# First full version of a two-layer pre-norm graph-attention kernel in raw Bass: constant setup, then per-batch looped layers on four engines

A Trainium2 kernel in raw Bass, reviewed for correctness before it was run.

## The reference

~~~python
import numpy as np
import jax
import jax.numpy as jnp
def _softmax(x, axis=-1):
    return jax.nn.softmax(x, axis=axis)
def _gelu(x):
    return jax.nn.gelu(x, approximate=True)
def _silu(x):
    return jax.nn.silu(x)
def _sigmoid(x):
    return jax.nn.sigmoid(x)
def _layernorm(x, axis=-1, eps=1e-5):
    m = jnp.mean(x, axis=axis, keepdims=True)
    v = jnp.var(x, axis=axis, keepdims=True)
    return (x - m) / jnp.sqrt(v + eps)
def _scatter_add(tgt, idx, src, axis=0):
    return tgt.at[idx].add(src)
def _segment_sum(src, seg, n):
    return jax.ops.segment_sum(src, seg, n)
kernel_name = 'mk_adj_preln_d2_adj_256_c91f43'
def setup_inputs(seed: int = 0):
    np.random.seed(seed)
    _w = jnp.asarray
    def _rec_inputs():
        import jax
        import jax.numpy as jnp
        _gk = jax.random.key(seed)
        x = -0.0002928 + 1 * jax.random.normal(jax.random.fold_in(_gk, 1), (16, 1024, 256), jnp.float32)
        _w = (1.0 + jnp.arange(1024, dtype=jnp.float32)) ** -0.5
        _w = _w / _w.mean()
        _pij = jnp.clip(0.03125 * _w[:, None] * _w[None, :], 0.0, 1.0)
        _a = jax.random.uniform(jax.random.fold_in(_gk, 2), (16, 1024, 1024)) < _pij
        adj = _a.astype(jnp.int32)
        return x, adj
    x, adj = _rec_inputs()
    def _L0_gnn_setup():
        import jax, jax.numpy as jnp
        import numpy as np
        LEAKY_SLOPE = 0.2
        NEG_INF = -9000000000000000.0
        def _edge_scores(h, a_k):
            e = jnp.einsum('bid,bjd->bij', h * a_k[:, 0], h)
            return jax.nn.leaky_relu(e, negative_slope=LEAKY_SLOPE)
        key = jax.random.key(seed)
        k1, k2, k3, k4, k5, k6 = jax.random.split(key, 6)
        B, N, D = (32, 512, 256)
        hidden = jax.random.normal(k1, (B, N, D), dtype=jnp.float32)
        adj = jax.random.randint(k2, (B, N, N), 0, 5, dtype=jnp.int32)
        a_0 = jax.random.normal(k3, (D, 1), dtype=jnp.float32)
        a_1 = jax.random.normal(k4, (D, 1), dtype=jnp.float32)
        a_2 = jax.random.normal(k5, (D, 1), dtype=jnp.float32)
        a_3 = jax.random.normal(k6, (D, 1), dtype=jnp.float32)
        return {'hidden': hidden, 'adj': adj, 'a_0': a_0, 'a_1': a_1, 'a_2': a_2, 'a_3': a_3}
    _L0_gnn_all = _L0_gnn_setup()
    _L0_gnn_in = {k: v for k, v in _L0_gnn_all.items() if k in ('a_0', 'a_1', 'a_2', 'a_3', )}
    del _L0_gnn_all
    def _L1_gnn_setup():
        import jax, jax.numpy as jnp
        import numpy as np
        B, N, D = (8, 1024, 256)
        H, HO = (4, 64)
        T = 5
        NEG = -1000000000.0
        EPS = 1e-06
        key = jax.random.key(seed)
        ks = jax.random.split(key, 6)
        nodes_embed = jax.random.normal(ks[0], (B, N, D), dtype=jnp.float32)
        node_adj = jax.random.randint(ks[1], (B, N, N), 0, T + 1)
        W = jax.random.normal(ks[2], (H, D, HO), dtype=jnp.float32) * (1.0 / np.sqrt(D))
        a_src = jax.random.normal(ks[3], (H, T, HO), dtype=jnp.float32) * 0.1
        a_dst = jax.random.normal(ks[4], (H, T, HO), dtype=jnp.float32) * 0.1
        bias = jnp.zeros((H, HO), dtype=jnp.float32)
        ln_gamma = jnp.ones((H, HO), dtype=jnp.float32)
        ln_beta = jnp.zeros((H, HO), dtype=jnp.float32)
        return {'nodes_embed': nodes_embed, 'node_adj': node_adj, 'W': W, 'a_src': a_src, 'a_dst': a_dst, 'bias': bias, 'ln_gamma': ln_gamma, 'ln_beta': ln_beta}
    _L1_gnn_all = _L1_gnn_setup()
    _L1_gnn_in = {k: v for k, v in _L1_gnn_all.items() if k in ('W', 'a_src', 'a_dst', 'bias', 'ln_gamma', 'ln_beta', )}
    del _L1_gnn_all
    return {
        "x": x,
        "adj": adj,
        "L0_gnn_a_0": _L0_gnn_in["a_0"],
        "L0_gnn_a_1": _L0_gnn_in["a_1"],
        "L0_gnn_a_2": _L0_gnn_in["a_2"],
        "L0_gnn_a_3": _L0_gnn_in["a_3"],
        "L1_gnn_W": _L1_gnn_in["W"],
        "L1_gnn_a_src": _L1_gnn_in["a_src"],
        "L1_gnn_a_dst": _L1_gnn_in["a_dst"],
        "L1_gnn_bias": _L1_gnn_in["bias"],
        "L1_gnn_ln_gamma": _L1_gnn_in["ln_gamma"],
        "L1_gnn_ln_beta": _L1_gnn_in["ln_beta"],
    }
def reference(x, adj, L0_gnn_a_0, L0_gnn_a_1, L0_gnn_a_2, L0_gnn_a_3, L1_gnn_W, L1_gnn_a_src, L1_gnn_a_dst, L1_gnn_bias, L1_gnn_ln_gamma, L1_gnn_ln_beta):
    import jax
    import jax.numpy as jnp
    def _L0_gnn_ref(hidden, adj, a_0, a_1, a_2, a_3):
        import jax, jax.numpy as jnp
        import numpy as np
        LEAKY_SLOPE = 0.2
        NEG_INF = -9000000000000000.0
        def _edge_scores(h, a_k):
            e = jnp.einsum('bid,bjd->bij', h * a_k[:, 0], h)
            return jax.nn.leaky_relu(e, negative_slope=LEAKY_SLOPE)
        h = hidden
        e_0 = _edge_scores(h, a_0)
        e_1 = _edge_scores(h, a_1)
        e_2 = _edge_scores(h, a_2)
        e_3 = _edge_scores(h, a_3)
        scores = jnp.where(adj == 1, e_0, NEG_INF)
        scores = jnp.where(adj == 2, e_1, scores)
        scores = jnp.where(adj == 3, e_2, scores)
        scores = jnp.where(adj == 4, e_3, scores)
        alpha = jax.nn.softmax(scores, axis=-1)
        return jnp.einsum('bij,bjd->bid', alpha, h)
    def _L1_gnn_ref(nodes_embed, node_adj, W, a_src, a_dst, bias, ln_gamma, ln_beta):
        import jax, jax.numpy as jnp
        import numpy as np
        B, N, D = (8, 1024, 256)
        H, HO = (4, 64)
        T = 5
        NEG = -1000000000.0
        EPS = 1e-06
        h = jnp.einsum('bnd,hde->bhne', nodes_embed, W)
        e_src = jnp.einsum('bhne,hte->bhtn', h, a_src)
        e_dst = jnp.einsum('bhne,hte->bhtn', h, a_dst)
        n_types = a_src.shape[1]
        weight = jnp.zeros(h.shape[:2] + (h.shape[2], h.shape[2]), dtype=h.dtype)
        for t in range(n_types):
            mask = (node_adj == t + 1).astype(h.dtype)[:, None]
            weight = weight + mask * (e_src[:, :, t, :, None] + e_dst[:, :, t, None, :])
        weight = jax.nn.leaky_relu(weight, negative_slope=0.01)
        weight = jnp.where(node_adj[:, None] == 0, NEG, weight)
        attention = jax.nn.softmax(weight, axis=-1)
        dst = jnp.einsum('bhij,bhje->bhie', attention, h) + bias[None, :, None, :]
        out = jax.nn.relu(dst) + h
        mu = out.mean(axis=-1, keepdims=True)
        var = out.var(axis=-1, keepdims=True)
        out = (out - mu) / jnp.sqrt(var + EPS) * ln_gamma[None, :, None, :] + ln_beta[None, :, None, :]
        b, hh, n, e = out.shape
        return out.transpose(0, 2, 1, 3).reshape(b, n, hh * e)
    h = jnp.maximum(_layernorm(x, axis=-1), 0.0)
    x = x + _L0_gnn_ref(h, adj, L0_gnn_a_0, L0_gnn_a_1, L0_gnn_a_2, L0_gnn_a_3)
    h = jnp.maximum(_layernorm(x, axis=-1), 0.0)
    x = x + _L1_gnn_ref(h, adj, L1_gnn_W, L1_gnn_a_src, L1_gnn_a_dst, L1_gnn_bias, L1_gnn_ln_gamma, L1_gnn_ln_beta)
    return x
_drawn_inputs = setup_inputs
def setup_inputs(seed=0):
    import zlib
    import numpy as np
    out = dict(_drawn_inputs(seed))
    spreads = {'L1_gnn_bias': (0.0, 0.1), 'L1_gnn_ln_gamma': (1.0, 0.2), 'L1_gnn_ln_beta': (0.0, 0.1)}
    factors = {'L1_gnn_a_src': 11.089}
    for name, (base, spread) in spreads.items():
        noise = np.random.default_rng([zlib.crc32(name.encode()), seed]).standard_normal(out[name].shape)
        drawn = base * np.exp(spread * noise) if base else spread * noise
        out[name] = jnp.asarray(drawn.astype(out[name].dtype))
    for name, factor in factors.items():
        out[name] = (out[name] * factor).astype(out[name].dtype)
    return out
~~~

## The kernel

A first version; none has passed the check yet.

The kernel computes both graph-attention layers with their layer norms and residuals in fp32, looping over 16 batches and 8 row tiles with hand-placed semaphores. A setup block folds the attention vectors into the projection weights and spreads bias, gamma and beta over all partitions. Layer 0 builds masked edge scores from scaled transposed features. Layer 1 broadcasts the destination scores once per batch with a selector matmul, adds the source score as a ScalarE bias, and finishes with a per-head norm before the store.

~~~python
from contextlib import ExitStack
import concourse.bass as bass
from concourse import mybir
ALU = mybir.AluOpType
ACT = mybir.ActivationFunctionType
F32 = mybir.dt.float32
BF16 = mybir.dt.bfloat16
I32 = mybir.dt.int32
U8 = mybir.dt.uint8
AX_X = mybir.AxisListType.X
P = 128
B, N, D = 16, 1024, 256
R = N // P
C = D // P
K0 = 4
H, E, T1 = 4, 64, 5
HT = H * T1
WN = D + 2 * HT
LN_EPS = 1e-5
HEAD_EPS = 1e-6
SLOPE0, SLOPE1 = 0.2, 0.01
NEG0, NEG1 = -9000000000000000.0, -1000000000.0
class Steps:
    def __init__(self, eng, sem, start=0):
        self.eng, self.sem, self.start, self.n = eng, sem, start, 0
    def did(self, ins):
        ins.then_inc(self.sem, 1)
        self.n += 1
    def settle(self):
        self.eng.wait_ge(self.sem, self.start + self.n)
def constants(nc, ctx, ins):
    sb = lambda name, shape, dt: ctx.enter_context(nc.sbuf_tensor(name, shape, dt))
    sem = lambda name: ctx.enter_context(nc.semaphore(name))
    k = {
        "ident": sb("ident", [P, P], F32),
        "aT": sb("aT", [P, C, K0], F32),
        "wa": sb("wa", [P, C, WN], F32),
        "sel": sb("sel", [2 * HT, HT, P], F32),
        "bgb": sb("bgb", [P, 3, D], F32),
        "eps": sb("eps", [P, 2], F32),
    }
    ident, aT, wa, sel, bgb, eps = (k[n] for n in ("ident", "aT", "wa", "sel", "bgb", "eps"))
    with ExitStack() as own:
        tb = lambda name, shape, dt: own.enter_context(nc.sbuf_tensor(name, shape, dt))
        pb = lambda name, shape: own.enter_context(nc.psum_tensor(name, shape, F32))
        sm = lambda name: own.enter_context(nc.semaphore(name))
        attn_rows = tb("attn_rows", [2 * HT, E], F32)
        attn_cols = tb("attn_cols", [E, 2 * HT], F32)
        wT = tb("wT", [E, H, D], F32)
        rows = tb("rows", [1, 3, D], F32)
        ones = tb("ones", [1, P], F32)
        ps_wT = pb("ps_wT", [P, 2, 512])
        ps_wa = pb("ps_wa", [P, C, 2 * HT])
        ps_rows = pb("ps_rows", [P, 2, 512])
        ps_at = pb("ps_at", [P, 512])
        w_in, rows_in, attn_in = sm("w_in"), sm("rows_in"), sm("attn_in")
        filled, ident_ready, turned, turned_out, folded, spread = (
            sm(n) for n in ("filled", "ident_ready", "turned", "turned_out", "folded", "spread"))
        block = own.enter_context(nc.Block())
        @block.sync
        def _(sp):
            for h in range(H):
                sp.dma_start(wa[:, :, h * E:(h + 1) * E],
                             ins["L1_gnn_W"][h].rearrange("(c p) e -> p c e", p=P)).then_inc(w_in, 16)
            for k_, name in enumerate(["L0_gnn_a_0", "L0_gnn_a_1", "L0_gnn_a_2", "L0_gnn_a_3"]):
                sp.dma_start(aT[:, :, k_:k_ + 1],
                             ins[name].rearrange("(c p) o -> p c o", p=P),
                             allow_slow_non_contiguous=True).then_inc(w_in, 16)
            sp.wait_ge(w_in, 16 * (H + K0))
        @block.scalar
        def _(act):
            for i, name in enumerate(["L1_gnn_a_src", "L1_gnn_a_dst"]):
                act.dma_start(attn_rows[i * HT:(i + 1) * HT, :],
                              ins[name].rearrange("h t e -> (h t) e")).then_inc(attn_in, 16)
            for i, name in enumerate(["L1_gnn_bias", "L1_gnn_ln_gamma", "L1_gnn_ln_beta"]):
                act.dma_start(rows[:, i, :], ins[name].rearrange("(o h) e -> o (h e)", o=1)).then_inc(rows_in, 16)
            act.wait_ge(rows_in, 48)
        @block.gpsimd
        def _(pool):
            pool.memset(ident[:], 0.0).then_inc(filled, 1)
            pool.memset(sel[:], 0.0).then_inc(filled, 1)
            pool.memset(ones[:], 1.0).then_inc(filled, 1)
            pool.memset(eps[:, 0:1], LN_EPS).then_inc(filled, 1)
            pool.memset(eps[:, 1:2], HEAD_EPS).then_inc(filled, 1)
            pool.wait_ge(filled, 5)
            pool.affine_select(out=ident[:], in_=ident[:], compare_op=ALU.not_equal, fill=1.0, base=0,
                               pattern=[[-1, P]], channel_multiplier=1).then_inc(ident_ready, 1)
            pool.affine_select(out=sel[:], in_=sel[:], compare_op=ALU.not_equal, fill=1.0, base=-HT,
                               pattern=[[-1, HT], [0, P]], channel_multiplier=1).then_inc(ident_ready, 1)
            pool.wait_ge(ident_ready, 2)
        @block.tensor
        def _(pe):
            pe.wait_ge(ident_ready, 2)
            pe.wait_ge(w_in, 16 * (H + K0))
            pe.wait_ge(attn_in, 32)
            for h in range(H):
                for c in range(C):
                    last = pe.transpose(ps_wT[0:E, h // 2, (h % 2) * D + c * P:(h % 2) * D + (c + 1) * P],
                                        wa[:, c, h * E:(h + 1) * E], ident[:])
            last = pe.transpose(ps_at[0:E, 0:2 * HT], attn_rows[:], ident[0:2 * HT, 0:2 * HT])
            last.then_inc(turned, 1)
            pe.wait_ge(rows_in, 48)
            pe.wait_ge(filled, 5)
            flat = rows[:, :, :].rearrange("p a d -> p (a d)")
            pe.matmul(ps_rows[:, 0, :], ones[:], flat[:, 0:512], start=True, stop=True)
            pe.matmul(ps_rows[:, 1, 0:D], ones[:], flat[:, 512:768], start=True, stop=True).then_inc(spread, 1)
            pe.wait_ge(turned_out, 2)
            for c in range(C):
                for h in range(H):
                    for s in range(2):
                        col = s * HT + h * T1
                        last = pe.matmul(ps_wa[:, c, col:col + T1], wT[:, h, c * P:(c + 1) * P],
                                         attn_cols[:, col:col + T1], start=True, stop=True)
            last.then_inc(folded, 1)
        @block.vector
        def _(dve):
            dve.wait_ge(turned, 1)
            dve.tensor_copy(wT[:].rearrange("p (a b) d -> p a (b d)", a=2), ps_wT[0:E, :, :]).then_inc(turned_out, 1)
            dve.tensor_copy(attn_cols[:], ps_at[0:E, 0:2 * HT]).then_inc(turned_out, 1)
            dve.wait_ge(spread, 1)
            flat = bgb[:].rearrange("p a d -> p (a d)")
            dve.tensor_copy(flat[:, 0:512], ps_rows[:, 0, :])
            dve.tensor_copy(flat[:, 512:768], ps_rows[:, 1, 0:D])
            dve.wait_ge(folded, 1)
            dve.tensor_copy(wa[:, :, D:WN], ps_wa[:])
    return k
def general_path(nc, k, ins, out, flag):
    x, adj = ins["x"], ins["adj"]
    ident, aT, wa, sel, bgb, eps = (k[n] for n in ("ident", "aT", "wa", "sel", "bgb", "eps"))
    with ExitStack() as ctx:
        sb = lambda name, shape, dt: ctx.enter_context(nc.sbuf_tensor("g_" + name, shape, dt))
        pb = lambda name, shape: ctx.enter_context(nc.psum_tensor("g_" + name, shape, F32))
        sem = lambda name: ctx.enter_context(nc.semaphore("g_" + name))
        xs = sb("xs", [P, R, D], F32)
        hs = sb("hs", [P, R, D], F32)
        hT = sb("hT", [P, C, N], F32)
        stats = sb("stats", [P, R, 6], F32)
        mv = sb("mv", [P, R, 2], F32)
        sd = sb("sd", [P, R], F32)
        rstd = sb("rstd", [P, R], F32)
        shift = sb("shift", [P, R], F32)
        adj_t = sb("adj_t", [P, N], I32)
        masks = sb("masks", [P, T1 + 1, N], U8)
        lhs = sb("lhs", [P, K0, C, P], F32)
        S = sb("S", [P, N], F32)
        tmp = sb("tmp", [P, N], F32)
        probs = sb("probs", [P, N], F32)
        pT = sb("pT", [P, R, P], F32)
        neg = sb("neg", [P, N], F32)
        nm = sb("nm", [P, 1], F32)
        rs = sb("rs", [P, 1], F32)
        rinv = sb("rinv", [P, 1], F32)
        hw = sb("hw", [P, R, WN], F32)
        hwt = sb("hwt", [P, WN], F32)
        eT = sb("eT", [2 * HT, N], F32)
        dst = sb("dst", [P, HT, N], F32)
        ot = sb("ot", [P, D], F32)
        hst = sb("hst", [P, H, 6], F32)
        hmv = sb("hmv", [P, H, 2], F32)
        hsd = sb("hsd", [P, H], F32)
        hrs = sb("hrs", [P, H], F32)
        ps_e = pb("ps_e", [P, 4, 512])
        ps_t = pb("ps_t", [P, 2, 512])
        ps_o = pb("ps_o", [P, 512])
        x_in, adj_in, masked = sem("x_in"), sem("adj_in"), sem("masked")
        stats_ready, sd_ready, norm_ready, h_ready = sem("stats_ready"), sem("sd_ready"), sem("norm_ready"), sem("h_ready")
        hT_psum, hT_ready = sem("hT_psum"), sem("hT_ready")
        ln_step, t0_step, t1_step, pre_step, neg_ready = sem("ln_step"), sem("t0_step"), sem("t1_step"), sem("pre_step"), sem("neg_ready")
        lhs_ready, e_ready, e_copied, e_used = sem("lhs_ready"), sem("e_ready"), sem("e_copied"), sem("e_used")
        m_ready, p_ready, pt_psum, pt_ready = sem("m_ready"), sem("p_ready"), sem("pt_psum"), sem("pt_ready")
        o_ready, o_used = sem("o_ready"), sem("o_used")
        proj_ready, proj_used, row_ready, row_used = sem("proj_ready"), sem("proj_used"), sem("row_ready"), sem("row_used")
        src_ready, z_ready, z_used = sem("src_ready"), sem("z_ready"), sem("z_used")
        m1_ready, p1_ready, pt1_psum, pt1_ready, o1_ready, o1_used = (
            sem(n) for n in ("m1_ready", "p1_ready", "pt1_psum", "pt1_ready", "o1_ready", "o1_used"))
        hst_ready, hsd_ready, out_ready, out_stored = sem("hst_ready"), sem("hsd_ready"), sem("out_ready"), sem("out_stored")
        block = ctx.enter_context(nc.Block())
        def guarded(eng, body):
            if flag is None:
                body()
            else:
                need = eng.value_load(flag, min_val=0, max_val=1)
                with eng.If(need > 0):
                    body()
        @block.sync
        def _(sp):
            def body():
                with sp.Fori(0, B) as b:
                    sp.wait_ge(out_stored, b * (16 * R))
                    sp.dma_start(xs[:], x[b, :, :].rearrange("(r p) d -> p r d", p=P)).then_inc(x_in, 16)
                    for layer in range(2):
                        with sp.Fori(0, R) as t:
                            sp.wait_ge(masked, b * (2 * R) + layer * R + t)
                            sp.dma_start(adj_t[:], adj[b, bass.ts(t, P), :]).then_inc(adj_in, 16)
                            if layer:
                                sp.wait_ge(out_ready, b * R + t + 1)
                                sp.dma_start(out[b, bass.ts(t, P), :], ot[:]).then_inc(out_stored, 16)
                sp.wait_ge(out_stored, 16 * R * B)
            guarded(sp, body)
        @block.tensor
        def _(pe):
            def transpose_h(n):
                pe.wait_ge(h_ready, n)
                for r in range(R):
                    for c in range(C):
                        last = pe.transpose(ps_e[:, 2 * c + r // 4, (r % 4) * P:(r % 4 + 1) * P],
                                            hs[:, r, c * P:(c + 1) * P], ident[:])
                last.then_inc(hT_psum, 1)
            def transpose_p():
                for j in range(R):
                    last = pe.transpose(ps_t[:, j // 4, (j % 4) * P:(j % 4 + 1) * P],
                                        probs[:, j * P:(j + 1) * P], ident[:])
                return last
            def body():
                with pe.Fori(0, B) as b:
                    transpose_h(b * 2 + 1)
                    pe.wait_ge(hT_ready, b * 2 + 1)
                    with pe.Fori(0, R) as t:
                        n = b * R + t
                        pe.wait_ge(lhs_ready, n + 1)
                        for q in range(K0):
                            pe.wait_ge(e_used, n * K0 + max(q - 1, 0))
                            for half in range(2):
                                for c in range(C):
                                    last = pe.matmul(ps_e[:, 2 * (q % 2) + half, :], lhs[:, q, c, :],
                                                     hT[:, c, half * 512:(half + 1) * 512],
                                                     start=(c == 0), stop=(c == C - 1))
                            last.then_inc(e_ready, 1)
                        pe.wait_ge(p_ready, n + 1)
                        transpose_p().then_inc(pt_psum, 1)
                        pe.wait_ge(pt_ready, n + 1)
                        for j in range(R):
                            last = pe.matmul(ps_o[:, 0:D], pT[:, j, :], hs[:, j, :],
                                             start=(j == 0), stop=(j == R - 1))
                        last.then_inc(o_ready, 1)
                    transpose_h(b * 2 + 2)
                    pe.wait_ge(hT_ready, b * 2 + 2)
                    for r in range(R):
                        if r >= 4:
                            pe.wait_ge(proj_used, b * R + r - 3)
                        for c in range(C):
                            last = pe.matmul(ps_e[:, r % 4, 0:WN], hT[:, c, r * P:(r + 1) * P], wa[:, c, :],
                                             start=(c == 0), stop=(c == C - 1))
                        last.then_inc(proj_ready, 1)
                    for half in range(2):
                        for c in range(C):
                            last = pe.matmul(ps_t[0:2 * HT, half, :], wa[:, c, D:WN],
                                             hT[:, c, half * 512:(half + 1) * 512],
                                             start=(c == 0), stop=(c == C - 1))
                    last.then_inc(row_ready, 1)
                    pe.wait_ge(row_used, b * (HT + 1) + 1)
                    pe.wait_ge(proj_used, b * R + R)
                    for r in range(HT):
                        if r >= 2:
                            pe.wait_ge(row_used, b * (HT + 1) + r)
                        for half in range(2):
                            last = pe.matmul(ps_e[:, 2 * (r % 2) + half, :], sel[:, r, :],
                                             eT[:, half * 512:(half + 1) * 512], start=True, stop=True)
                        last.then_inc(row_ready, 1)
                    with pe.Fori(0, R) as t:
                        for h in range(H):
                            n = b * (R * H) + t * H + h
                            pe.wait_ge(p1_ready, n + 1)
                            transpose_p().then_inc(pt1_psum, 1)
                            pe.wait_ge(pt1_ready, n + 1)
                            pe.wait_ge(o1_used, b * (R * H) + t * H)
                            for j in range(R):
                                last = pe.matmul(ps_o[:, h * E:(h + 1) * E], pT[:, j, :],
                                                 hw[:, j, h * E:(h + 1) * E], start=(j == 0), stop=(j == R - 1))
                            last.then_inc(o1_ready, 1)
            guarded(pe, body)
        @block.scalar
        def _(act):
            def norm(n):
                act.wait_ge(stats_ready, n)
                act.activation(sd[:], mv[:, :, 1], ACT.Sqrt, bias=eps[:, 0:1]).then_inc(sd_ready, 1)
                act.wait_ge(norm_ready, n)
                for r in range(R):
                    last = act.activation(hs[:, r, :], xs[:, r, :], ACT.Relu,
                                          bias=shift[:, r:r + 1], scale=rstd[:, r:r + 1])
                last.then_inc(h_ready, 1)
            def body():
                with act.Fori(0, B) as b:
                    norm(b * 2 + 1)
                    with act.Fori(0, R) as t:
                        n = b * R + t
                        for q in range(K0):
                            act.wait_ge(e_ready, n * K0 + q + 1)
                            act.wait_ge(e_used, n * K0 + q)
                            act.activation(tmp[:], ps_e[:, 2 * (q % 2):2 * (q % 2) + 2, :].rearrange("p a n -> p (a n)"),
                                           ACT.Copy).then_inc(e_copied, 1)
                        act.wait_ge(m_ready, n + 1)
                        act.activation(probs[:], S[:], ACT.Exp, bias=nm[:], accum_out=rs[:]).then_inc(p_ready, 1)
                        act.wait_ge(pt_psum, n + 1)
                        act.activation(pT[:].rearrange("p j i -> p (j i)"), ps_t[:].rearrange("p a n -> p (a n)"),
                                       ACT.Copy).then_inc(pt_ready, 1)
                    norm(b * 2 + 2)
                    act.wait_ge(row_ready, b * (HT + 1) + 1)
                    act.activation(eT[:], ps_t[0:2 * HT].rearrange("p a n -> p (a n)"), ACT.Copy).then_inc(row_used, 1)
                    for r in range(HT):
                        act.wait_ge(row_ready, b * (HT + 1) + r + 2)
                        act.activation(dst[:, r, :], ps_e[:, 2 * (r % 2):2 * (r % 2) + 2, :].rearrange("p a n -> p (a n)"),
                                       ACT.Copy).then_inc(row_used, 1)
                    act.wait_ge(row_used, b * (HT + 1) + HT + 1)
                    with act.Fori(0, R) as t:
                        act.wait_ge(src_ready, b * R + t + 1)
                        for h in range(H):
                            n = b * (R * H) + t * H + h
                            for q in range(T1):
                                act.wait_ge(z_used, n * T1 + q)
                                col = D + h * T1 + q
                                act.activation(tmp[:], dst[:, h * T1 + q, :], ACT.Identity,
                                               bias=hwt[:, col:col + 1]).then_inc(z_ready, 1)
                            act.wait_ge(m1_ready, n + 1)
                            act.activation(probs[:], S[:], ACT.Exp, bias=nm[:], accum_out=rs[:]).then_inc(p1_ready, 1)
                            act.wait_ge(pt1_psum, n + 1)
                            act.activation(pT[:].rearrange("p j i -> p (j i)"), ps_t[:].rearrange("p a n -> p (a n)"),
                                           ACT.Copy).then_inc(pt1_ready, 1)
                        act.wait_ge(hst_ready, b * R + t + 1)
                        act.activation(hsd[:], hmv[:, :, 1], ACT.Sqrt, bias=eps[:, 1:2]).then_inc(hsd_ready, 1)
            guarded(act, body)
        LN_STEPS, T0_STEPS, T1_STEPS = 2, 3 + K0, 7 + 4 * H
        @block.vector
        def _(dve):
            def norm(n, first):
                s = Steps(dve, ln_step, first)
                for r in range(R):
                    last = dve.bn_stats(stats[:, r, :], xs[:, r, :])
                s.did(last)
                s.settle()
                for r in range(R):
                    last = dve.bn_aggr(mv[:, r, :], stats[:, r, :])
                last.then_inc(stats_ready, 1)
                dve.wait_ge(sd_ready, n)
                s.did(dve.reciprocal(rstd[:], sd[:]))
                s.settle()
                dve.scalar_tensor_tensor(shift[:], mv[:, :, 0], -1.0, rstd[:], ALU.mult, ALU.mult).then_inc(norm_ready, 1)
                dve.wait_ge(hT_psum, n)
                for c in range(C):
                    last = dve.tensor_copy(hT[:, c, :], ps_e[:, 2 * c:2 * c + 2, :].rearrange("p a n -> p (a n)"))
                last.then_inc(hT_ready, 1)
                dve.wait_ge(hT_ready, n)
                assert s.n == LN_STEPS
            def body():
                dve.memset(neg[:], NEG1).then_inc(neg_ready, 1)
                dve.wait_ge(neg_ready, 1)
                with dve.Fori(0, B) as b:
                    dve.wait_ge(x_in, b * 16 + 16)
                    norm(b * 2 + 1, b * (2 * LN_STEPS))
                    with dve.Fori(0, R) as t:
                        n = b * R + t
                        s = Steps(dve, t0_step, n * T0_STEPS)
                        for q in range(K0):
                            for c in range(C):
                                last = dve.tensor_scalar(lhs[:, q, c, :], hT[:, c, bass.ts(t, P)],
                                                         aT[:, c, q:q + 1], None, ALU.mult)
                        last.then_inc(lhs_ready, 1)
                        dve.wait_ge(adj_in, b * (32 * R) + t * 16 + 16)
                        for q in range(K0):
                            last = dve.tensor_scalar(masks[:, q, :], adj_t[:], float(q + 1), None, ALU.is_equal)
                        last.then_inc(masked, 1)
                        s.did(dve.memset(S[:], NEG0))
                        s.settle()
                        dve.wait_ge(masked, b * (2 * R) + t + 1)
                        for q in range(K0):
                            dve.wait_ge(e_copied, n * K0 + q + 1)
                            s.did(dve.scalar_tensor_tensor(
                                tmp[:], ps_e[:, 2 * (q % 2):2 * (q % 2) + 2, :].rearrange("p a n -> p (a n)"),
                                SLOPE0, tmp[:], ALU.mult, ALU.max))
                            s.settle()
                            dve.copy_predicated(S[:], masks[:, q, :], tmp[:]).then_inc(e_used, 1)
                        dve.wait_ge(e_used, n * K0 + K0)
                        dve.tensor_reduce(nm[:], S[:], AX_X, ALU.max, negate=True).then_inc(m_ready, 1)
                        dve.wait_ge(o_ready, n + 1)
                        s.did(dve.reciprocal(rinv[:], rs[:]))
                        s.settle()
                        s.did(dve.scalar_tensor_tensor(xs[:, bass.ts(t, 1), :].rearrange("p a d -> p (a d)"), ps_o[:, 0:D], rinv[:],
                                                       xs[:, bass.ts(t, 1), :].rearrange("p a d -> p (a d)"), ALU.mult, ALU.add))
                        s.settle()
                        assert s.n == T0_STEPS
                    norm(b * 2 + 2, b * (2 * LN_STEPS) + LN_STEPS)
                    for r in range(R):
                        dve.wait_ge(proj_ready, b * R + r + 1)
                        dve.tensor_copy(hw[:, r, :], ps_e[:, r % 4, 0:WN]).then_inc(proj_used, 1)
                    dve.wait_ge(proj_used, b * R + R)
                    with dve.Fori(0, R) as t:
                        n = b * R + t
                        s = Steps(dve, t1_step, n * T1_STEPS)
                        dve.tensor_copy(hwt[:], hw[:, bass.ts(t, 1), :].rearrange("p a d -> p (a d)")).then_inc(src_ready, 1)
                        dve.wait_ge(src_ready, n + 1)
                        dve.wait_ge(adj_in, b * (32 * R) + t * 16 + (16 * R + 16))
                        for q in range(T1 + 1):
                            last = dve.tensor_scalar(masks[:, q, :], adj_t[:], float(q), None, ALU.is_equal)
                        last.then_inc(masked, 1)
                        dve.wait_ge(masked, b * (2 * R) + t + (R + 1))
                        dve.wait_ge(out_stored, n * 16)
                        for h in range(H):
                            nh = n * H + h
                            s.did(dve.memset(S[:], 0.0))
                            for q in range(T1):
                                dve.wait_ge(z_ready, nh * T1 + q + 1)
                                s.settle()
                                dve.copy_predicated(S[:], masks[:, q + 1, :], tmp[:]).then_inc(z_used, 1)
                                dve.wait_ge(z_used, nh * T1 + q + 1)
                            s.did(dve.scalar_tensor_tensor(S[:], S[:], SLOPE1, S[:], ALU.mult, ALU.max))
                            s.settle()
                            s.did(dve.copy_predicated(S[:], masks[:, 0, :], neg[:]))
                            s.settle()
                            dve.tensor_reduce(nm[:], S[:], AX_X, ALU.max, negate=True).then_inc(m1_ready, 1)
                            dve.wait_ge(o1_ready, nh + 1)
                            s.did(dve.reciprocal(rinv[:], rs[:]))
                            s.settle()
                            dve.tensor_scalar(ot[:, h * E:(h + 1) * E], ps_o[:, h * E:(h + 1) * E], rinv[:], None,
                                              ALU.mult).then_inc(o1_used, 1)
                        dve.wait_ge(o1_used, n * H + H)
                        s.did(dve.tensor_tensor(ot[:], ot[:], bgb[:, 0, :], ALU.add))
                        s.settle()
                        s.did(dve.scalar_tensor_tensor(ot[:], ot[:], 0.0, hwt[:, 0:D], ALU.max, ALU.add))
                        s.settle()
                        for h in range(H):
                            last = dve.bn_stats(hst[:, h, :], ot[:, h * E:(h + 1) * E])
                        s.did(last)
                        s.settle()
                        for h in range(H):
                            last = dve.bn_aggr(hmv[:, h, :], hst[:, h, :])
                        last.then_inc(hst_ready, 1)
                        dve.wait_ge(hsd_ready, n + 1)
                        s.did(dve.reciprocal(hrs[:], hsd[:]))
                        s.settle()
                        for h in range(H):
                            last = dve.tensor_scalar(ot[:, h * E:(h + 1) * E], ot[:, h * E:(h + 1) * E],
                                                     hmv[:, h, 0:1], hrs[:, h:h + 1], ALU.subtract, ALU.mult)
                        s.did(last)
                        s.settle()
                        s.did(dve.tensor_tensor(ot[:], ot[:], bgb[:, 1, :], ALU.mult))
                        s.settle()
                        s.did(dve.tensor_tensor(ot[:], ot[:], bgb[:, 2, :], ALU.add))
                        s.settle()
                        dve.tensor_tensor(ot[:], ot[:], xs[:, bass.ts(t, 1), :].rearrange("p a d -> p (a d)"), ALU.add).then_inc(out_ready, 1)
                        assert s.n == T1_STEPS
            guarded(dve, body)
def program(nc, ins, out):
    with ExitStack() as ctx:
        k = constants(nc, ctx, ins)
        general_path(nc, k, ins, out, None)
_INS = ["x", "adj", "L0_gnn_a_0", "L0_gnn_a_1", "L0_gnn_a_2", "L0_gnn_a_3", "L1_gnn_W", "L1_gnn_a_src",
        "L1_gnn_a_dst", "L1_gnn_bias", "L1_gnn_ln_gamma", "L1_gnn_ln_beta"]
def kernel(**inputs):
    import numpy as _np
    import concourse.bacc as _bacc
    from concourse import mybir as _mybir
    from concourse.bass_utils import run_bass_kernel_spmd as _run
    nc = _bacc.Bacc("TRN2", target_bir_lowering=False, num_devices=1)
    arrays, aps = {}, {}
    for name in _INS:
        a = _np.ascontiguousarray(inputs[name])
        arrays[f"in_{name}"] = a
        aps[name] = nc.dram_tensor(f"in_{name}", a.shape, _mybir.dt.from_np(a.dtype), kind="ExternalInput").ap()
    out = nc.dram_tensor("out_0", (B, N, D), F32, kind="ExternalOutput").ap()
    program(nc, aps, out)
    r = _run(nc, [arrays], core_ids=[0])
    return r.results[0]["out_0"]
~~~

## The check

The check is the build for the chip, then a run in the instruction-level simulator with its race detector on. The run must end, and the outputs must be finite and agree with the reference within bounds. The ways it can end:

A. it passes
B. a data race: two accesses to the same memory (SBUF, PSUM or DRAM) that nothing orders, a PSUM bank conflict among them
C. a semaphore race: a wait that different increments can meet, or an increment or clear that is not ordered with a wait and can change what the wait sees
D. deadlock or hang: instructions wait on each other for ever, whether the build finds the cycle, the simulator stops, or the run times out
E. NaN or inf turns up in an output or on the way
F. wrong values: finite, but they differ from the reference by more than the check allows
G. a read of memory that was never written or still holds another tile's data, or an access out of bounds
H. the build refuses the kernel: no space, an operand or instruction that the hardware rules do not allow, or a check of the builder such as low-precision accumulation
I. the chip stops the program with an error

## The review, before the run

**PSUM, `ps_e`.** In layer 0, score q uses bank pair `q % 2`.
- PE waits `e_used >= n * K0 + max(q - 1, 0)`, so q=2 needs one release and q=3 needs two. That is the earlier user of the same pair.
- ACT copies the pair only after `e_used >= n*K0+q`, and DVE reads it after `e_copied`, so ACT and DVE never share a bank at one time.
- In the projection, bank `r % 4` is rewritten at r=4 after `b * R + r - 3`, which is one release.
- Before the row broadcasts PE waits `proj_used, b * R + R`. For r >= 2, `row_used >= b*21 + r` counts `eT` plus rows 0 to r-2. This is exact.

**`ps_t` and `ps_o`.** `ps_t` alternates strictly through `pt_psum`/`pt_ready`, `row_ready`/`row_used` and `pt1_psum`/`pt1_ready`.

`ps_o` in layer 1 looks thin. `pe.wait_ge(o1_used, b * (R * H) + t * H)` does not count heads within the tile, yet all four heads share a bank. What orders them is that DVE's `tensor_scalar` on head h-1 precedes the `tensor_reduce` that raises `m1_ready` for head h. ACT's exp needs that, and PE needs `p1_ready`. VectorE is strict FIFO, so the read is done before PE writes. `start=(j == 0)` clears bits for the bank, but earlier heads' groups are closed and their data stays, as the Trainium skill's PSUM page states.

**Buffers.**
- `tmp` is guarded by `e_used` and `z_used`.
- `S`, `rs` and `nm` are reused only after `o_ready` or `o1_ready`.
- `hs` is rewritten after `stats_ready`, which follows the last `o_ready`.
- `xs` is reloaded after `out_stored >= b*128`.
- `ot` is rewritten after `out_stored >= n*16`, so only one store is in flight.
- `adj_t` is reloaded after `masked`, so only one adjacency load is in flight.

**Same-engine hazards.** The skill's VectorE page says a DVE result is not safe for the next DVE op without a semaphore. Each dependent pair has a settle or an explicit wait. Successive `copy_predicated` writes to `S` in layer 0 are ordered through ACT's `e_used` wait and `e_copied`. In layer 1 they are ordered by `z_used`.

**Counts.** LN is 2. T0 is memset, 4 scores, reciprocal and update, giving 7. T1 is 4 per head plus 7, giving 23. Per batch, `adj_in` rises 256, `masked` 16 and `row_ready` 21. All match the wait expressions, and no semaphore has more than one producing engine or queue.

**Deadlock.** SP loads tile t before it waits for that tile's output, and DVE needs only that load and the previous store. No cycle found.

**Layout and values.**
- `sel` selects row `HT + r`, the destination score.
- The source column `D + h * T1 + q` is right.
- Masks `q + 1` match type q.
- `max(s*x, x)` is leaky ReLU for both slopes.
- An empty row gives exp(0) everywhere, hence uniform attention, as in the reference.
- The head norm, its epsilon, gamma, beta and residual follow the reference order.

**Uninitialised reads.** `ps_wa` has all 40 columns per chunk written. The copy of `ps_t` covers only 40 partitions, and `hw` copies only 296 columns.

**Space.** SBUF comes to about 174 KB per partition. PSUM needs 6 banks in setup if each tensor is padded to a bank, then 7.

**Least trusted place.** This is the setup block and its handover. `ps_wa` is `[P, C, 2 * HT]`, 320 bytes, and sits before `ps_rows`, while its neighbours are whole banks. If allocation were not bank-granular, `ps_rows[:, 0, :]` would cross a bank and the build would refuse it. The setup tensors and semaphores are also released and may be reused, so the code leans on the block's closing barrier and on semaphores restarting at zero. SP, ACT and GpSimd each end the setup block with a wait on their last outstanding work. DVE's unsignalled final copies precede its later increments in program order.

Chances: A 64%, B 8%, C 6%, D 4%, E 1%, F 4%, G 2%, H 10%, I 1%.

Forecast: A.

## The result

The version passed the check.

## Why

The build, the simulator run and the race detector all accepted this version. No earlier try and no run with a line removed is shown, so each slip below is reasoned from the code and not run.

**`ps_o` across heads in layer 1.** PE waits for `o1_used, b * (R * H) + t * H`, which counts only whole tiles, although four heads share the bank. For head h, PE first needs `p1_ready`, which ACT raises after `m1_ready`. DVE raises that on the `tensor_reduce` for head h, which stands after the `tensor_scalar` that read head h-1 from `ps_o`. The order comes from that chain. Moving the `tensor_scalar` after the next reduce could let PE write the bank while DVE reads it.

**`ps_e` in layer 0.** PE waits `n * K0 + max(q - 1, 0)`. At q=2 that is one release of this tile, so score 0 has left pair 0. At q=3 it is two, so score 1 has left pair 1. Using `max(q - 2, 0)` would let q=2 overwrite pair 0 before its read.

**ACT and DVE on the same pair.** ACT copies the pair into `tmp`, and DVE waits for `e_copied` before it reads the same banks. ACT moves on only after `act.wait_ge(e_used, n * K0 + q)`. Without the `e_copied` wait, both engines could read one bank at once, and `tmp` could be read before it is written.

**`ps_e` as broadcast buffer.** For r >= 2 PE waits `b * (HT + 1) + r`. That counts the `eT` copy and rows 0 to r-2, so the pair of row r is free. Leaving the `eT` copy out of the count would give `r - 1` and free the pair one row early, so row r-2 could be overwritten in flight. With `r + 1`, PE would wait for row r-1, still correct but with less overlap.

**DMA buffers.** The load of `adj_t` waits for `masked` at `b * (2 * R) + layer * R + t`, which counts all earlier tiles. Thus only one load is in flight, and `adj_in` reaching the next multiple of 16 can only mean that load. DVE writes `ot` only after `out_stored, n * 16`. Reloading `xs` waits for `b * (16 * R)`, all earlier stores. SP issues the layer-1 load before it waits for `out_ready`; in the opposite order DVE would wait for `adj_in` from a load that SP had not issued, while SP waited for DVE's output.

**Same-engine reads.** Dependent DVE steps go through `s.settle()` or an explicit wait. The totals 2, 7 and 23 agree with the bodies, and the asserts check them while the code is traced. A missing step in a total would otherwise make later trips' waits pass early.

**Values.** `base=-HT` makes `sel` pick row HT + r, the destination score; `base=0` would have added source scores along the neighbour axis. A row with no neighbours has equal scores, so its maximum cancels and attention is uniform, as in the reference.

**Space.** SBUF comes to about 174 KB per partition, against roughly 208 KiB usable. PSUM takes 7 banks in the main block.

The result does not settle how the setup block's closing barrier and semaphore reuse work inside the builder, nor how PSUM tensors are placed. It shows only that they were sound here. The margin of the numerical agreement is not shown.

## On a chip

A run on a chip is not shown. The Trainium skill's page "ScalarE: Activation LUTs" gives `Sqrt` and `Exp` as table approximations off by tens to hundreds of ULP, and the agreement of the norms and softmaxes with the reference remains to be measured there. The code alternates `Sqrt` and `Exp` in every layer-1 tile, and nothing shown gives its run time.

## The review in hindsight

The forecast was right. The deciding step was the one on `ps_o`: the review saw that `o1_used` does not count heads within a tile, and then followed `tensor_reduce`, `m1_ready` and `p1_ready` to find the order elsewhere. Stopping at the thin wait would have pointed to a data race. It also gave three semaphore totals per batch and the step counts 2, 7 and 23, where the usual counting faults would show.

One statement is loose. The review says "SP, ACT and GpSimd each end the setup block with a wait on their last outstanding work". ACT waits only for `rows_in`; its two `attn_in` loads are separate, and waiting for the later `rows_in` loads does not prove here that these two have landed. The line that closes this is on another engine: `pe.wait_ge(attn_in, 32)`. The conclusion stands, but for a different reason than the one given.

The worry about `ps_wa` being shorter than a bank was left as a conditional. The code does not decide it, and the build accepted the layout.

## What to carry to other kernels

When a wait on a shared PSUM bank counts fewer releases than there are reuses, look for a longer chain through the other engines before calling it a race, and name every link. Then treat each link as load-bearing, because moving one instruction can remove it.

Keep one DMA in flight per semaphore, or wait for the total of all of them, and find the wait for each load on whichever engine has it. In looped kernels with computed semaphore targets, recount the increments of one whole trip against the multiplier in every wait.
